# A change to a kernel

A Trainium2 kernel in Tile for eight cores. Each change is traced through the code before it is run; then its result is given, and at the end why.

## The inputs

From the reference program:

~~~python
kernel_name = 'mk_macaron_d1_jaxref_r8_138754'
~~~

The reference program's inputs, by name, type and shape, before any split over the cores:

~~~text
L0_attn_x: bfloat16 [2, 1024, 128]
L0_attn_Wq: bfloat16 [128, 128]
L0_attn_bq: bfloat16 [128]
L0_attn_Wk: bfloat16 [128, 1024]
L0_attn_bk: bfloat16 [1024]
L0_attn_Wv: bfloat16 [128, 1024]
L0_attn_bv: bfloat16 [1024]
L0_attn_Wo: bfloat16 [1024, 128]
L0_attn_bo: bfloat16 [128]
L0_attn_Wc: bfloat16 [8, 64]
L0_ffn_group_centroids: bfloat16 [8, 128]
L0_ffn_expert_centroids: bfloat16 [32, 128]
L0_ffn_bias: bfloat16 [32]
L0_ffn_wg: bfloat16 [32, 128, 256]
L0_ffn_wu: bfloat16 [32, 128, 256]
L0_ffn_wd: bfloat16 [32, 256, 128]
L0_ffn_sg: bfloat16 [128, 256]
L0_ffn_su: bfloat16 [128, 256]
L0_ffn_sd: bfloat16 [256, 128]
~~~

## The kernel

This version passes the check below.

~~~python
import contextlib
import numpy as np
import concourse.bass as bass
from concourse import mybir
F32 = mybir.dt.float32
BF = mybir.dt.bfloat16
AF = mybir.ActivationFunctionType
OP = mybir.AluOpType
AX = mybir.AxisListType
R8 = ("core_a", "core_b", "hbm")
GROUPS = [list(range(8))]
E, G, H, D = 32, 8, 256, 128
CAP = 320
def input_shard_spec():
    return {
        "L0_attn_x": (None, R8, None),
        "L0_attn_Wq": (None, R8),
        "L0_attn_bq": (R8,),
        "L0_attn_Wk": (None, R8),
        "L0_attn_Wv": (None, R8),
    }
def kernel(tc, ins, outs):
    nc = tc.nc
    st = contextlib.ExitStack()
    with st:
        st.enter_context(tc.manual_schedule(engines={mybir.EngineType.PE, mybir.EngineType.DVE}))
        clock = [0.0]
        chains = []
        def spawn(gen, delay=0.0):
            chains.append([clock[0] + delay, gen])
        nested = [False]
        def tick(dt):
            clock[0] += dt
            if nested[0]:
                return
            nested[0] = True
            due = [c for c in chains if c[0] <= clock[0]]
            for c in due:
                with tc.high_priority():
                    lat = next(c[1], None)
                if lat is None:
                    chains.remove(c)
                else:
                    c[0] = clock[0] + lat
            nested[0] = False
        def drain(gen):
            if nested[0]:
                for _ in gen:
                    pass
                chains[:] = [c for c in chains if c[1] is not gen]
            while any(c[1] is gen for c in chains):
                tick(0.25)
        cst = st.enter_context(tc.sbuf_pool(name="cst", bufs=1))
        sb = st.enter_context(tc.sbuf_pool(name="sb", bufs=1))
        ps = st.enter_context(tc.psum_pool(name="ps", bufs=1))
        dram = st.enter_context(tc.tile_pool(name="dram", bufs=3, space=bass.MemoryType.DRAM))
        def psA(name, shape=(128, 512), dt=F32):
            return ps.tile(list(shape), dt, name=name, tag="A", bufs=6)
        def psX(name, shape, dt=F32):
            return ps.tile(list(shape), dt, name=name, tag="X", bufs=2)
        def after(dmas, mm):
            for d in dmas:
                tc.add_manual_dep(d.ins, mm.ins.name, mybir.DependencyInfo(
                    mybir.DependencyClass.Sync, mybir.DependencyReason.DATA), reason="pace the weight loads")
        x_bf = cst.tile([128, 2, D], BF, name="x_bf")
        cent_bf = cst.tile([G + E, D], BF, name="cent_bf")
        sgu = cst.tile([128, 2, H], BF, name="sgu")
        bias_bf = cst.tile([128, E], BF, name="bias_bf")
        nc.sync.dma_start(out=x_bf[:], in_=ins["L0_attn_x"].rearrange("b p d -> p b d"))
        nc.scalar.dma_start(out=cent_bf[0:G, :], in_=ins["L0_ffn_group_centroids"][:, :])
        nc.sync.dma_start(out=cent_bf[G:, :], in_=ins["L0_ffn_expert_centroids"][:, :])
        nc.scalar.dma_start(out=bias_bf[:], in_=ins["L0_ffn_bias"][:].unsqueeze(0).broadcast_to([128, E]))
        nc.sync.dma_start(out=sgu[:, 0, :], in_=ins["L0_ffn_sg"][:, :])
        nc.sync.dma_start(out=sgu[:, 1, :], in_=ins["L0_ffn_su"][:, :])
        wg = cst.tile([128, E, H], BF, name="wg")
        wu = cst.tile([128, E, H], BF, name="wu")
        wd = cst.tile([128, E, 2, D], BF, name="wd")
        sd = cst.tile([128, 2, D], BF, name="sd")
        warm = cst.tile([128, 512], BF, name="warm")
        nc.vector.memset(warm[:], 0.0)
        dum = cst.tile([128, 1], F32, name="dum")
        nc.vector.memset(dum[:], 0.0)
        nc.scalar.activation(out=dum[:], in_=dum[:], func=AF.Silu)
        pwm = psA("pwm")
        def warmup(n):
            for _ in range(n):
                nc.tensor.matmul(pwm[:], lhsT=warm[:, 0:128], rhs=warm[:], start=True, stop=True)
        def wload(c0, c1):
            a = nc.sync.dma_start(out=wg[:, c0:c1, :], in_=ins["L0_ffn_wg"][c0:c1].rearrange("e d h -> d e h"))
            b = nc.sync.dma_start(out=wu[:, c0:c1, :], in_=ins["L0_ffn_wu"][c0:c1].rearrange("e d h -> d e h"))
            return [a, b]
        def wdload(c0, c1):
            return [nc.sync.dma_start(
                out=wd[:, c0:c1, :, :], in_=ins["L0_ffn_wd"][c0:c1].rearrange("e (p j) d -> p e j d", j=2))]
        wload(0, 2)
        wload(2, 4)
        wload(4, 8)
        nc.sync.dma_start(out=sd[:], in_=ins["L0_ffn_sd"].rearrange("(p j) d -> p j d", j=2))
        wload(8, 12)
        wload(12, 16)
        wload(16, 20)
        tab = np.zeros((8, 8, 128), np.float32)
        for r in range(8):
            tab[r, :r, :] = 1.0
        tabd = nc.inline_tensor(tab)
        rmask = cst.tile([8, 128], F32, name="rmask")
        pid = nc.sync.partition_id()
        nc.sync.dma_start(out=rmask[:], in_=tabd[bass.ds(pid, 1), :, :].rearrange("o k m -> (o k) m"))
        idb = cst.tile([128, 128], BF, name="idb")
        idf = cst.tile([128, 128], F32, name="idf")
        for t in (idb, idf):
            nc.gpsimd.memset(t[:], 0.0)
            nc.gpsimd.affine_select(out=t[:], in_=t[:], compare_op=OP.not_equal, fill=1.0, base=0,
                                    pattern=[[-1, 128]], channel_multiplier=1)
        cpow = cst.tile([128, 2], F32, name="cpow")
        nc.vector.memset(cpow[:], -0.5)
        ones_bf = cst.tile([128, 128], BF, name="ones_bf")
        nc.vector.memset(ones_bf[:], 1.0)
        ones8 = cst.tile([8, 128], F32, name="ones8")
        nc.vector.memset(ones8[:], 1.0)
        tri = cst.tile([128, 128], BF, name="tri")
        x0 = sb.tile([128, 2, D], F32, name="x0")
        def ln_stats(xt, bs, nm):
            n = len(bs)
            s6 = sb.tile([128, n, 6], F32, name="s6" + nm)
            mv = sb.tile([128, n, 2], F32, name="mv" + nm)
            rstd = sb.tile([128, n], F32, name="rstd" + nm)
            ve = sb.tile([128, n], F32, name="ve" + nm)
            for k, b in enumerate(bs):
                nc.vector.bn_stats(out=s6[:, k, :], in_=xt[:, b, :])
            for k, b in enumerate(bs):
                nc.vector.bn_aggr(out=mv[:, k, :], in_=s6[:, k, :])
            nc.vector.tensor_scalar(out=ve[:], in0=mv[:, :, 1], scalar1=1e-5, scalar2=None, op0=OP.add)
            nc.gpsimd.tensor_tensor(out=rstd[:], in0=ve[:], in1=cpow[:, 0:n], op=OP.pow)
            return mv, rstd
        ch = cst.tile([128, G + E], BF, name="ch")
        cl = cst.tile([128, G + E], BF, name="cl")
        def centroids():
            n = G + E
            c6 = sb.tile([n, 6], F32, name="c6")
            cmv = sb.tile([n, 2], F32, name="cmv")
            cn = sb.tile([n, D], F32, name="cn")
            css = sb.tile([n, 1], F32, name="css")
            crn = sb.tile([n, 1], F32, name="crn")
            nc.vector.bn_stats(out=c6[:], in_=cent_bf[:])
            nc.vector.bn_aggr(out=cmv[:], in_=c6[:])
            nc.vector.scalar_tensor_tensor(out=css[:], in0=cmv[:, 0:1], scalar=cmv[:, 0:1], in1=cmv[:, 1:2], op0=OP.mult, op1=OP.add)
            nc.vector.tensor_scalar(out=css[:], in0=css[:], scalar1=float(D), scalar2=1e-24, op0=OP.mult, op1=OP.max)
            nc.gpsimd.tensor_tensor(out=crn[:], in0=css[:], in1=cpow[0:n, 0:1], op=OP.pow)
            yield
            nc.vector.tensor_scalar(out=cn[:], in0=cent_bf[:], scalar1=cmv[:, 0:1], scalar2=crn[:], op0=OP.subtract, op1=OP.mult)
            pc = psA("pc", [128, n])
            nc.tensor.transpose(pc[:], cn[:], idf[0:n, 0:n])
            nc.scalar.copy(out=ch[:], in_=pc[:])
            nc.vector.tensor_tensor(out=cl[:], in0=pc[:], in1=ch[:], op=OP.subtract)
        class Moe:
            def __init__(self, xt, bs, nm, n_early, n_pe, chunks, prior=None, src=None):
                self.n_pe, self.chunks = n_pe, chunks
                self.xt, self.bs, self.nm, self.n_early, self.prior = xt, bs, nm, n_early, prior
                self.src = xt if src is None else src
                self.n = len(bs)
                self.W = 128 * self.n
                self.misc = psA
                self.acc = {}
                self.nacc = {b: 0 for b in bs}
            def stats(self):
                nm, n, W, xt = self.nm, self.n, self.W, self.src
                self.mv, self.rstd = ln_stats(xt, self.bs, nm)
                if xt is x_bf:
                    pr = psA("pr" + nm, [128, n, 128], BF)
                    for k, b in enumerate(self.bs):
                        nc.tensor.transpose(pr[:, k, :], xt[:, b, :], idb[:])
                    self.sT = [sb.tile([128, W], BF, name="xr" + nm)]
                    nc.scalar.copy(out=self.sT[0][:], in_=pr[:].rearrange("p k t -> p (k t)"))
            def normed(self):
                nm, n, W, xt, mv, rstd = self.nm, self.n, self.W, self.src, self.mv, self.rstd
                raw = xt is x_bf
                dt = BF if raw else F32
                xh = sb.tile([128, n, D], dt, name="xh" + nm)
                for k, b in enumerate(self.bs):
                    nc.vector.tensor_scalar(out=xh[:, k, :], in0=xt[:, b, :], scalar1=mv[:, k, 0:1],
                                            scalar2=rstd[:, k:k + 1], op0=OP.subtract, op1=OP.mult)
                self.xh = xh
            def turned(self):
                nm, n, W, xh = self.nm, self.n, self.W, self.xh
                raw = self.src is x_bf
                dt = BF if raw else F32
                ident = idb if raw else idf
                self.xT = sb.tile([128, W], BF, name="xT" + nm)
                pT = psA("pT" + nm, [128, n, 128], dt)
                for k in range(n):
                    nc.tensor.transpose(pT[:, k, :], xh[:, k, :], ident[:])
                pTf = pT[:].rearrange("p k t -> p (k t)")
                nc.scalar.copy(out=self.xT[:], in_=pTf)
                if not raw:
                    xTl = sb.tile([128, W], BF, name="xTl" + nm)
                    nc.vector.tensor_tensor(out=xTl[:], in0=pTf, in1=self.xT[:], op=OP.subtract)
                    self.sT = [self.xT, xTl]
            def inverse(self):
                nm, n, mv, rstd = self.nm, self.n, self.mv, self.rstd
                raw = self.src is x_bf
                n2 = sb.tile([128, n], F32, name="n2" + nm)
                self.inv = sb.tile([128, n], F32, name="inv" + nm)
                nc.gpsimd.tensor_tensor(out=n2[:], in0=rstd[:], in1=rstd[:], op=OP.mult)
                nc.gpsimd.tensor_tensor(out=n2[:], in0=n2[:], in1=mv[:, :, 1], op=OP.mult)
                nc.gpsimd.tensor_scalar(out=n2[:], in0=n2[:], scalar1=float(D), scalar2=1e-24, op0=OP.mult, op1=OP.max)
                nc.gpsimd.tensor_tensor(out=self.inv[:], in0=n2[:], in1=cpow[:, 0:n], op=OP.pow)
                if raw:
                    nc.gpsimd.tensor_tensor(out=self.inv[:], in0=self.inv[:], in1=rstd[:], op=OP.mult)
            def scores(self):
                nm, n = self.nm, self.n
                psc = self.misc("psc" + nm, [128, n, G + E])
                for k in range(n):
                    pairs = [(self.sT[0], ch), (self.sT[0], cl)] + [(t, ch) for t in self.sT[1:]]
                    for q, (t, c) in enumerate(pairs):
                        nc.tensor.matmul(psc[:, k, :], lhsT=t[:, k * 128:(k + 1) * 128], rhs=c[:],
                                         start=(q == 0), stop=(q == len(pairs) - 1))
                self.psc = psc
            def select(self):
                nm, n, sc = self.nm, self.n, self.psc
                t8 = sb.tile([128, n, 8], F32, name="t8" + nm)
                pen = sb.tile([128, n, G], F32, name="pen" + nm)
                bp = sb.tile([128, n, E], F32, name="bp" + nm)
                mk = sb.tile([128, n, E], F32, name="mk" + nm)
                e8 = sb.tile([128, n, 8], F32, name="e8" + nm)
                msk = sb.tile([128, n, E], BF, name="msk" + nm)
                self.msk = msk
                for k in range(n):
                    nc.vector.max(out=t8[:, k, :], in_=sc[:, k, 0:G])
                for k in range(n):
                    nc.vector.tensor_scalar(out=pen[:, k, :], in0=sc[:, k, 0:G], scalar1=t8[:, k, 3:4], scalar2=-1e9,
                                            op0=OP.is_lt, op1=OP.mult)
                for k in range(n):
                    nc.vector.tensor_tensor(
                        out=bp[:, k, :].rearrange("p (g q) -> p g q", q=4),
                        in0=bias_bf[:].rearrange("p (g q) -> p g q", q=4),
                        in1=pen[:, k, :].unsqueeze(2).broadcast_to([128, G, 4]), op=OP.add)
                for k in range(n):
                    nc.vector.scalar_tensor_tensor(out=mk[:, k, :], in0=sc[:, k, G:], scalar=self.inv[:, k:k + 1],
                                                   in1=bp[:, k, :], op0=OP.mult, op1=OP.add)
                for k in range(n):
                    nc.vector.max(out=e8[:, k, :], in_=mk[:, k, :])
                for k in range(n):
                    nc.vector.tensor_scalar(out=msk[:, k, :], in0=mk[:, k, :], scalar1=e8[:, k, 3:4], scalar2=None, op0=OP.is_ge)
                self.mk, self.e8 = mk, e8
            def count(self):
                nm, n, msk, mk, e8 = self.nm, self.n, self.msk, self.mk, self.e8
                pct = self.misc("pct" + nm, [1, n * E])
                nc.tensor.matmul(pct[:], lhsT=ones_bf[:, 0:1], rhs=msk[:].rearrange("p k e -> p (k e)"), start=True, stop=True)
                cnt = sb.tile([1, n * E], F32, name="cnt" + nm)
                self.cnts = sb.tile([8, n * E], F32, name="cnts" + nm)
                nc.vector.tensor_copy(out=cnt[:], in_=pct[:])
                with tc.collective(replica_groups=GROUPS, shared_outs=[self.cnts[:]], sems=1) as cc:
                    (recv,) = cc.sems
                    inc = cc.remote_dma_broadcast_einops(self.cnts[:], cnt[:], remote_sem=recv, repeat="R p f -> S (R p) f")
                    cc.wait_inc(recv, inc, acquire=[self.cnts[:]])
                nb = sb.tile([128, n], F32, name="nb" + nm)
                nc.gpsimd.tensor_scalar(out=nb[:], in0=e8[:, :, 0], scalar1=-0.5, scalar2=None, op0=OP.mult)
                th = sb.tile([128, n, E], F32, name="th" + nm)
                for k in range(n):
                    nc.scalar.activation(out=th[:, k, :], in_=mk[:, k, :], func=AF.Tanh, scale=0.5, bias=nb[:, k:k + 1])
                om = sb.tile([128, n, E], F32, name="om" + nm)
                self.exs = sb.tile([128, n, E], F32, name="exs" + nm)
                nc.gpsimd.tensor_scalar(out=om[:], in0=th[:], scalar1=-1.0, scalar2=1.0, op0=OP.mult, op1=OP.add)
                nc.gpsimd.tensor_scalar(out=th[:], in0=th[:], scalar1=1.0, scalar2=None, op0=OP.add)
                yield 1.4
                nc.vector.reciprocal(out=om[:], in_=om[:])
                nc.gpsimd.tensor_tensor(out=th[:], in0=th[:], in1=om[:], op=OP.mult)
                nc.gpsimd.tensor_tensor(out=self.exs[:], in0=th[:], in1=msk[:], op=OP.mult)
            def position(self):
                nm, n, W = self.nm, self.n, self.W
                pos = self.misc("pos" + nm, [128, n, E])
                for k, b in enumerate(self.bs):
                    mms = [(tri[:], self.msk[:, k, :]), (rmask[:], self.cnts[:, k * E:(k + 1) * E])]
                    if b == 1:
                        first = self.cnts[:, 0:E] if n == 2 else self.prior.cnts[:, 0:E]
                        mms.append((ones8[:], first))
                    for q, (l, r) in enumerate(mms):
                        self.pos_mm = nc.tensor.matmul(pos[:, k, :], lhsT=l, rhs=r, start=(q == 0), stop=(q == len(mms) - 1))
                self.pos = pos
                if self is A:
                    after(wdload(12, 20) + wdload(0, 4), self.pos_mm)
            def weigh(self):
                nm, n, pos = self.nm, self.n, self.pos
                fl = lambda t: t[:].rearrange("p k e -> p (k e)")
                den = sb.tile([128, n], F32, name="den" + nm)
                gk = sb.tile([128, n, E], F32, name="gk" + nm)
                gate = sb.tile([128, n, E], BF, name="gate" + nm)
                nc.vector.tensor_reduce(out=den[:], in_=self.exs[:], axis=AX.X, op=OP.add)
                nc.vector.reciprocal(out=den[:], in_=den[:])
                nc.vector.scalar_tensor_tensor(out=fl(gk), in0=fl(pos), scalar=float(CAP), in1=fl(self.exs), op0=OP.is_lt, op1=OP.mult)
                nc.vector.tensor_tensor(out=gate[:], in0=gk[:], in1=den[:].unsqueeze(2).broadcast_to([128, n, E]), op=OP.mult)
                self.gate = gate
            def gates(self):
                nm, n, W, gate = self.nm, self.n, self.W, self.gate
                e0, nk = self.n_early, self.n_pe
                self.gb = sb.tile([128, E, W], BF, name="gb" + nm, tag="gb%d" % n, bufs=3 - n)
                per = 512 // W
                for e in range(e0, e0 + nk, per):
                    pg = psA("pgb", [128, per, W])
                    for k in range(per):
                        for t in range(n):
                            nc.tensor.matmul(pg[:, k, t * 128:(t + 1) * 128],
                                             lhsT=gate[:, t, e + k:e + k + 1].broadcast_to([128, 128]), rhs=idb[:], start=True, stop=True)
                    nc.scalar.copy(out=self.gb[:, e:e + per, :], in_=pg[:])
                pgt = self.misc("pgt" + nm, [E, n, 128], BF)
                for k in range(n):
                    nc.tensor.transpose(pgt[:, k, :], gate[:, k, :], idb[:])
                gT = sb.tile([E, W], BF, name="gT" + nm)
                nc.vector.tensor_copy(out=gT[:], in_=pgt[:].rearrange("e k t -> e (k t)"))
                gd = dram.tile([E, W], BF, name="gd" + nm)
                nc.sync.dma_start(out=gd[:], in_=gT[:])
                reads = []
                for c, step in self.chunks:
                    reads.append(nc.sync.dma_start(out=self.gb[:, c:c + step, :],
                                      in_=gd[c:c + step, :].unsqueeze(0).broadcast_to([128, step, W])))
                if self is A:
                    after(wdload(4, 8) + wload(20, 24) + wdload(20, 24) + wdload(8, 12) + wload(24, 28) + wdload(24, 28)
                          + wload(28, 32) + wdload(28, 32), reads[0])
            def up(self, es, c0, c1, evac_u=False):
                w = c1 - c0
                m = len(es)
                N = m * 2 * w
                pgt = psA("pg")
                put = psA("pu")
                pg = pgt[:, 0:N].rearrange("p (e j t) -> p e j t", e=m, j=2)
                pu = put[:, 0:N].rearrange("p (e j t) -> p e j t", e=m, j=2)
                gated = es[0] is not None and es[0] >= self.n_early
                xg = None
                if gated:
                    xg = sb.tile([128, m, w], BF, name="xg", bufs=6)
                    e0 = es[0]
                    nc.gpsimd.tensor_tensor(out=xg[:], in0=self.xT[:, c0:c1].unsqueeze(1).broadcast_to([128, m, w]),
                                            in1=self.gb[:, e0:e0 + m, c0:c1], op=OP.mult)
                for k, e in enumerate(es):
                    wv_ = (sgu[:, 0, :] if e is None else wg[:, e, :]).rearrange("p (q j) -> p j q", j=2)
                    for j in range(2):
                        nc.tensor.matmul(pg[:, k, j, :], lhsT=wv_[:, j, :], rhs=self.xT[:, c0:c1], start=True, stop=True)
                for k, e in enumerate(es):
                    wv_ = (sgu[:, 1, :] if e is None else wu[:, e, :]).rearrange("p (q j) -> p j q", j=2)
                    for j in range(2):
                        self.last = nc.tensor.matmul(pu[:, k, j, :], lhsT=wv_[:, j, :],
                                                     rhs=(xg[:, k, :] if gated else self.xT[:, c0:c1]), start=True, stop=True)
                def post():
                    s = sb.tile([128, 512], BF, name="s", bufs=4)
                    nc.scalar.activation(out=s[:, 0:N], in_=pgt[:, 0:N], func=AF.Silu)
                    if es[0] is None or gated:
                        h = sb.tile([128, 512], BF, name="h", bufs=6)
                    else:
                        h = sb.tile([128, 512], BF, name="hraw", bufs=20)
                    uin = put
                    if evac_u:
                        uin = sb.tile([128, 512], BF, name="u", bufs=4)
                        nc.scalar.copy(out=uin[:, 0:N], in_=put[:, 0:N])
                    nc.vector.tensor_tensor(out=h[:, 0:N], in0=s[:, 0:N], in1=uin[:, 0:N], op=OP.mult)
                    return h[:, 0:N].rearrange("p (e j t) -> p e j t", e=m, j=2)
                return post
            def gate_h(self, es, h, c0, c1):
                w = c1 - c0
                m = len(es)
                if True:
                    hg = sb.tile([128, m, 2, w], BF, name="hg", bufs=4)
                    for k, e in enumerate(es):
                        nc.vector.tensor_tensor(out=hg[:, k], in0=h[:, k],
                                                in1=self.gb[:, e, c0:c1].unsqueeze(1).broadcast_to([128, 2, w]), op=OP.mult)
                    return hg
            def down(self, es, h, c0, c1):
                w = c1 - c0
                for k, e in enumerate(es):
                    for j in range(2):
                        wj = sd[:, j, :] if e is None else wd[:, e, j, :]
                        for t in range(w // 128):
                            b = self.bs[c0 // 128 + t]
                            if b not in self.acc:
                                self.acc[b] = psX("acc" + self.nm, [128, 128])
                            n = self.nacc[b]
                            mm = nc.tensor.matmul(self.acc[b][:], lhsT=h[:, k, j, t * 128:(t + 1) * 128], rhs=wj,
                                             start=(n == 0), stop=(n == 2 * (E + 1) - 1))
                            self.nacc[b] += 1
                            self.last = mm
            def finish(self, b, xo):
                nc.vector.scalar_tensor_tensor(out=xo, in0=self.acc[b][:], scalar=0.5, in1=self.xt[:, b, :], op0=OP.mult, op1=OP.add)
            def chain(self):
                self.stats()
                yield 1.1
                self.normed()
                self.inverse()
                yield 0.25
                self.turned()
                yield 0.6
                yield from self.routing()
            def routing(self):
                self.scores()
                yield 0.2
                self.select()
                yield 1.6
                yield from self.count()
                yield 2.2
                self.position()
                yield 0.25
                self.weigh()
                yield 0.4
                self.gates()
        x1 = sb.tile([128, 2, D], F32, name="x1")
        NA = 12
        NJ = 20
        A = Moe(x0, [0, 1], "a", n_early=NA, n_pe=4, chunks=[(16, 4), (0, 4), (4, 8), (20, 12)], src=x_bf)
        class Stream:
            def __init__(self):
                self.wait, self.acts, self.nu = [], [], 0
            def act(self, lag):
                while len(self.wait) > lag:
                    M, es, post, c0, c1, keep = self.wait.pop(0)
                    h = post()
                    if keep is not None:
                        keep(es, h)
                    else:
                        self.acts.append((M, es, h, c0, c1))
            def downs(self, lag):
                while len(self.acts) > lag:
                    M, es, h, c0, c1 = self.acts.pop(0)
                    M.down(es, h, c0, c1)
                    for b in M.bs:
                        if M.nacc.get(b) == 2 * (E + 1):
                            del M.nacc[b]
                            M.done(b)
                    tick(0.26 if len(es) * (c1 - c0) > 128 else 0.13)
            def unit(self, M, es, c0, c1, keep=None, dt=0.53):
                self.nu += 1
                post = M.up(es, c0, c1, evac_u=(self.nu % 2 == 0))
                self.wait.append((M, es, post, c0, c1, keep))
                tick(dt)
                self.act(1)
            def early(self, M, lst, n, c0, c1):
                for _ in range(min(n, len(lst))):
                    es, h = lst.pop(0)
                    self.acts.append((M, es, M.gate_h(es, h, c0, c1), c0, c1))
            def flush(self):
                self.act(0)
                yield 0.9
                while self.acts:
                    self.downs(len(self.acts) - 1)
                    yield 0.1
        warmup(18)
        A.stats()
        cen = centroids()
        next(cen)
        warmup(4)
        A.normed()
        A.turned()
        for _ in cen:
            pass
        A.inverse()
        nc.gpsimd.tensor_copy(out=x0[:], in_=x_bf[:])
        nc.gpsimd.affine_select(out=tri[:], in_=ones_bf[:], compare_op=OP.is_gt, fill=0.0, base=0,
                                pattern=[[1, 128]], channel_multiplier=-1)
        S = Stream()
        early = [[], []]
        def keep_a(es, h):
            for b in range(2):
                early[b].append((es, h[:, :, :, b * 128:(b + 1) * 128]))
        S.unit(A, [None], 0, 256)
        spawn(A.routing())
        tick(0)
        for e in range(NA):
            S.unit(A, [e], 0, 256, keep=keep_a, dt=0.7)
        while not hasattr(A, "gb"):
            tick(0.25)
        for e in range(NA, NJ):
            S.unit(A, [e], 0, 256)
            if e >= NA + 2:
                for b in range(2):
                    S.early(A, early[b], 1, b * 128, (b + 1) * 128)
            S.downs(4)
        wk = cst.tile([128, 128], BF, name="wk")
        wv = cst.tile([128, 128], BF, name="wv")
        wq = cst.tile([128, 16], BF, name="wq")
        bq = cst.tile([128, 2], BF, name="bq")
        wo = cst.tile([128, 8, D], BF, name="wo")
        bvT = cst.tile([128, 8], BF, name="bvT")
        bo = cst.tile([1, D], BF, name="bo")
        wcbd = cst.tile([128, 128], BF, name="wcbd")
        kw = cst.tile([128, 128], BF, name="kw")
        wqp = cst.tile([128, 2, 128], BF, name="wqp")
        bqp = cst.tile([128, 2], F32, name="bqp")
        kb = cst.tile([128, 1], F32, name="kb")
        bob = cst.tile([128, D], F32, name="bob")
        vsb = cst.tile([128, 16, 2, 65], BF, name="vsb")
        onef = cst.tile([1, 128], F32, name="onef")
        nc.gpsimd.memset(wcbd[:], 0.0)
        nc.gpsimd.memset(bq[:], 0.0)
        def attn_loads(mm):
            def ld(**kw):
                after([nc.sync.dma_start(**kw)], mm)
            with nc.allow_non_contiguous_dma(reason="small weights"):
                ld(out=wk[:], in_=ins["L0_attn_Wk"][:, :])
                ld(out=wv[:], in_=ins["L0_attn_Wv"][:, :])
                ld(out=wq[:], in_=ins["L0_attn_Wq"][:, :])
                ld(out=wo[:], in_=ins["L0_attn_Wo"].rearrange("(r k) d -> k r d", k=128))
                ld(out=bvT[:], in_=ins["L0_attn_bv"].rearrange("(r k) -> k r", k=128))
                ld(out=bo[:], in_=ins["L0_attn_bo"][:].unsqueeze(0))
                for h in range(2):
                    ld(out=wcbd[64 * h:64 * h + 64, 32 * h:32 * h + 8], in_=ins["L0_attn_Wc"].rearrange("d l -> l d"))
                    ld(out=bq[32 * h:32 * h + 8, h:h + 1], in_=ins["L0_attn_bq"][8 * h:8 * h + 8].unsqueeze(1))
        def attn_setup():
            nc.gpsimd.memset(wqp[:], 0.0)
            nc.gpsimd.memset(vsb[:, :, :, 64:65], 1.0)
            nc.gpsimd.memset(kb[:], 0.0)
            nc.gpsimd.memset(onef[:], 1.0)
            for h in range(2):
                nc.gpsimd.tensor_copy(out=wqp[:, h, 32 * h:32 * h + 8], in_=wq[:, 8 * h:8 * h + 8])
            nc.gpsimd.tensor_copy(out=bqp[:], in_=bq[:])
            pw = psA("pw", [128, 128], BF)
            nc.tensor.transpose(pw[:], wk[:], idb[:])
            wkT = sb.tile([128, 128], BF, name="wkT")
            nc.scalar.copy(out=wkT[:], in_=pw[:])
            yield 0.6
            pk = psA("pk", [128, 128])
            nc.tensor.matmul(pk[:], lhsT=wkT[:], rhs=wcbd[:], start=True, stop=True)
            nc.scalar.copy(out=kw[:], in_=pk[:])
            yield 0.3
            pb = psA("pb", [1, 128])
            for r in range(8):
                nc.tensor.matmul(pb[:], lhsT=bvT[:, r:r + 1], rhs=wo[:, r, :], start=(r == 0), stop=(r == 7))
            br = sb.tile([1, 128], F32, name="br")
            nc.vector.tensor_tensor(out=br[:], in0=pb[:], in1=bo[:], op=OP.add)
            yield 0.6
            pbb = psA("pbb", [128, 128])
            nc.tensor.matmul(pbb[:], lhsT=onef[:], rhs=br[:], start=True, stop=True)
            nc.scalar.copy(out=bob[:], in_=pbb[:])
        hT = [cst.tile([128, 128], BF, name=f"hT{b}") for b in range(2)]
        hA = [cst.tile([128, 8, 128], BF, name=f"hA{b}") for b in range(2)]
        x1b = sb.tile([128, 2, D], F32, name="x1b")
        def gather_h(b):
            A.finish(b, x1[:, b, :])
            mv, rstd = ln_stats(x1, [b], f"h{b}")
            yield 1.9
            xh = sb.tile([128, D], BF, name="xhb", bufs=2)
            nc.vector.tensor_scalar(out=xh[:], in0=x1[:, b, :], scalar1=mv[:, 0, 0:1],
                                    scalar2=rstd[:, 0:1], op0=OP.subtract, op1=OP.mult)
            yield 0.25
            pT = psA("pTb", [128, 128], BF)
            nc.tensor.transpose(pT[:], xh[:], idb[:])
            nc.vector.tensor_copy(out=hT[b][:], in_=pT[:])
            with tc.collective(replica_groups=GROUPS, shared_outs=[hA[b][:]], sems=1) as cc:
                (recv,) = cc.sems
                inc = cc.remote_dma_broadcast_einops(hA[b][:], hT[b][:], remote_sem=recv, repeat="R p f -> S p R f")
                cc.wait_inc(recv, inc, acquire=[hA[b][:]])
        gather = [gather_h(b) for b in range(2)]
        A.done = lambda b: spawn(gather[b])
        attn_loads(A.last)
        for b in range(2):
            c0, c1 = b * 128, (b + 1) * 128
            for e in range(NJ, E, 2):
                S.unit(A, [e, e + 1], c0, c1)
                S.early(A, early[b], 2 if e == NJ + 2 else 1, c0, c1)
                S.downs(3)
                if b == 1 and e == NJ + 4:
                    spawn(attn_setup())
            S.early(A, early[b], 99, c0, c1)
        qm = [cst.tile([128, 8, 2, 128], BF, name=f"qm{b}") for b in range(2)]
        kt = [cst.tile([128, 1024], BF, name=f"kt{b}") for b in range(2)]
        yT = [cst.tile([128, 1024], BF, name=f"yT{b}") for b in range(2)]
        yTr = [cst.tile([128, 8, 128], BF, name=f"yTr{b}") for b in range(2)]
        def proj(b, c):
            hf = hA[b][:].rearrange("p r t -> p (r t)")
            cs = slice(c * 512, (c + 1) * 512)
            for h in range(2):
                pq = psA("pq")
                nc.tensor.matmul(pq[:], lhsT=wqp[:, h, :], rhs=hf[:, cs], start=True, stop=True)
                qo = qm[b][:, c * 4:c * 4 + 4, h, :]
                qi = pq[:].rearrange("p (i t) -> p i t", i=4)
                if h == 0 and b == 0 and c == 0:
                    nc.scalar.activation(out=qo, in_=qi, func=AF.Identity, bias=bqp[:, h:h + 1])
                else:
                    nc.vector.tensor_scalar(out=qo, in0=qi, scalar1=bqp[:, h:h + 1], scalar2=None, op0=OP.add)
            pkk = psA("pkk")
            nc.tensor.matmul(pkk[:], lhsT=kw[:], rhs=hf[:, cs], start=True, stop=True)
            if b == 0 and c == 0:
                nc.scalar.activation(out=kt[b][:, cs], in_=pkk[:], func=AF.Identity, bias=kb[:])
            else:
                nc.vector.tensor_scalar(out=kt[b][:, cs], in0=pkk[:], scalar1=kb[:], scalar2=None, op0=OP.add)
            pv = psA("pv", [128, 4, 2, 64])
            for jj in range(4):
                j8 = c * 4 + jj
                nc.tensor.matmul(pv[:, jj, :, :].rearrange("p h l -> p (h l)"), lhsT=hf[:, j8 * 128:(j8 + 1) * 128],
                                 rhs=wv[:], start=True, stop=True)
            nc.vector.tensor_copy(out=vsb[:, b * 8 + c * 4:b * 8 + c * 4 + 4, :, 0:64], in_=pv[:])
            tick(1.0)
        def attend(b, then, mids):
            blocks = [(i, j) for i in range(8) for j in range(i + 1)]
            where = {}
            todo = list(range(8))
            late = []
            def finish(i):
                while len(late) >= 2:
                    drain(late[0])
                pyx = psX("py", [128, 512])
                py = pyx[:, 0:130].rearrange("p (h c) -> p h c", h=2)
                for h in range(2):
                    for j in range(i + 1):
                        pt, q = where[i, j]
                        nc.tensor.matmul(py[:, h, :], lhsT=pt[:, q, h, :], rhs=vsb[:, b * 8 + j, h, :],
                                         start=(j == 0), stop=(j == i))
                rs = sb.tile([128, 2], F32, name="rs", bufs=3)
                nc.vector.reciprocal(out=rs[:], in_=py[:, :, 64])
                ys = sb.tile([128, 2, 64], BF, name="ys", bufs=3)
                nc.vector.tensor_tensor(out=ys[:], in0=py[:, :, 0:64], in1=rs[:].unsqueeze(2).broadcast_to([128, 2, 64]), op=OP.mult)
                def turn():
                    pyt = pyx[:, 256:320].bitcast(BF)
                    nc.tensor.transpose(pyt, ys[:].rearrange("p h l -> p (h l)"), idb[:])
                    nc.vector.tensor_copy(out=yT[b][:, i * 128:(i + 1) * 128], in_=pyt)
                    late.pop(0)
                    if i == 7:
                        spawn(then)
                        yield 0
                    yield from ()
                late.append(turn())
                spawn(late[-1], 1.0)
                tick(0.09 * (i + 1))
            nch = len(blocks) // 2
            LAG = 4
            for c in range(nch + LAG):
                if c < nch:
                    blk = blocks[c * 2:(c + 1) * 2]
                    pS = psA("pS", [128, 2, 256])
                    pt = sb.tile([128, 2, 2, 128], BF, name="pt", bufs=16)
                    for q, (i, j) in enumerate(blk):
                        where[i, j] = (pt, q)
                        nc.tensor.matmul(pS[:, q, :], lhsT=kt[b][:, j * 128:(j + 1) * 128],
                                         rhs=qm[b][:, i, :, :].rearrange("p h t -> p (h t)"), start=True, stop=True)
                    nc.scalar.activation(out=pt[:].rearrange("p n h t -> p n (h t)"), in_=pS[:], func=AF.Exp, scale=0.125)
                    for q, (i, j) in enumerate(blk):
                        if i == j:
                            nc.gpsimd.affine_select(out=pt[:, q, :, :], in_=pt[:, q, :, :], compare_op=OP.is_ge, fill=0.0,
                                                    base=0, pattern=[[0, 2], [1, 128]], channel_multiplier=-1)
                    tick(0.27)
                if c in mids:
                    mids[c]()
                done = (c - LAG + 1) * 2
                while todo and (todo[0] + 1) * (todo[0] + 2) // 2 <= done:
                    finish(todo.pop(0))
        def exchange_y(b):
            with tc.collective(replica_groups=GROUPS, shared_outs=[yTr[b][:]], sems=1) as cc:
                (recv,) = cc.sems
                inc = cc.remote_dma_broadcast_einops(yTr[b][:], yT[b][:].rearrange("p (s f) -> p s f", s=8), remote_sem=recv,
                                                     rearrange="R p S f -> S p R f")
                cc.wait_inc(recv, inc, acquire=[yTr[b][:]])
        x2 = sb.tile([128, 2, D], F32, name="x2")
        def out_proj(b):
            pa = psA("pao", [128, 128])
            for r in range(8):
                nc.tensor.matmul(pa[:], lhsT=yTr[b][:, r, :], rhs=wo[:, r, :], start=(r == 0), stop=(r == 7))
            return pa
        x3 = sb.tile([128, 2, D], BF, name="x3")
        xall = [cst.tile([128, 8, 128], BF, name=f"xall{b}") for b in range(2)]
        NE = [16, 16]
        CH = [(24, 8), (0, 16)]
        C = [Moe(x2, [0], "c", n_early=NE[0], n_pe=8, chunks=CH)]
        C.append(Moe(x2, [1], "d", n_early=NE[1], n_pe=8, chunks=CH, prior=C[0]))
        def prep(b):
            exchange_y(b)
            nc.gpsimd.tensor_tensor(out=x1b[:, b, :], in0=x1[:, b, :], in1=bob[:], op=OP.add)
            yield 2.6
            pa = out_proj(b)
            yield 0.5
            nc.vector.tensor_tensor(out=x2[:, b, :], in0=pa[:], in1=x1b[:, b, :], op=OP.add)
            yield from C[b].chain()
        def second():
            while gather[1] in [c[1] for c in chains] or S.acts:
                tick(0.25)
            proj(1, 0)
        prep0, prep1 = prep(0), prep(1)
        drain(gather[0])
        spawn(S.flush())
        tick(0)
        nc.scalar.activation(out=dum[:], in_=dum[:], func=AF.Exp)
        proj(0, 0)
        attend(0, prep0, {1: lambda: proj(0, 1), 13: second})
        attend(1, prep1, {1: lambda: proj(1, 1)})
        def emit_out(b):
            with tc.collective(replica_groups=GROUPS, shared_outs=[xall[b][:]], sems=1) as cc:
                (recv,) = cc.sems
                inc = cc.remote_dma_broadcast_einops(xall[b][:], x3[:, b, :], remote_sem=recv, repeat="R p f -> S p R f")
                cc.wait_inc(recv, inc, acquire=[xall[b][:]])
            nc.sync.dma_start(out=outs[0][b].rearrange("(r p) d -> p r d", r=8), in_=xall[b][:])
        for M, b in ((C[0], 0), (C[1], 1)):
            M.done = lambda b, M=M: (M.finish(b, x3[:, b, :]), emit_out(b))
        nc_early = [[], []]
        for b in range(2):
            M = C[b]
            while not hasattr(M, "mk"):
                tick(0.25)
            lst = nc_early[b]
            keep = lambda es, h, lst=lst: lst.append((es, h))
            S.unit(M, [None], 0, 128)
            for e in range(0, M.n_early, 2):
                S.unit(M, [e, e + 1], 0, 128, keep=keep)
                S.downs(max(0, 2 - e // 2))
            while not hasattr(M, "gb"):
                tick(0.25)
            for e in range(M.n_early, E, 2):
                S.unit(M, [e, e + 1], 0, 128)
                if e >= M.n_early + 2:
                    S.early(M, lst, 1, 0, 128)
                S.downs(3)
            S.early(M, lst, 99, 0, 128)
        for _ in S.flush():
            pass
~~~

## The check

Each version is built for the chip and then run in the instruction-level simulator with its race detector on. The run must end, and the outputs must be finite and agree with the reference within bounds. A version can fail by a data race, a semaphore race, a deadlock, NaN or inf, wrong values, a read of memory that it has not written, or a refusal by the build. The simulator fills memory that was never written with NaN and refuses most reads of bytes that still belong to an earlier tile. Tile gives a tile its slot at its first write; tiles of one tag take their slots in the order in which the code first writes them, while other ready work may be reordered; a deadlock over slots is found when the kernel is built.

## Change 1, to the kernel above

~~~diff
--- before.py
+++ after.py
@@ -159,6 +159,8 @@
                 self.xt, self.bs, self.nm, self.n_early, self.prior = xt, bs, nm, n_early, prior
                 self.src = xt if src is None else src
                 self.n = len(bs)
+                self.slow = 1.0
+                self.ngated = 0
                 self.W = 128 * self.n
                 self.misc = psA
                 self.acc = {}
@@ -201,9 +203,9 @@
                 raw = self.src is x_bf
                 n2 = sb.tile([128, n], F32, name="n2" + nm)
                 self.inv = sb.tile([128, n], F32, name="inv" + nm)
-                nc.gpsimd.tensor_tensor(out=n2[:], in0=rstd[:], in1=rstd[:], op=OP.mult)
-                nc.gpsimd.tensor_tensor(out=n2[:], in0=n2[:], in1=mv[:, :, 1], op=OP.mult)
-                nc.gpsimd.tensor_scalar(out=n2[:], in0=n2[:], scalar1=float(D), scalar2=1e-24, op0=OP.mult, op1=OP.max)
+                nc.vector.tensor_tensor(out=n2[:], in0=rstd[:], in1=rstd[:], op=OP.mult)
+                nc.vector.scalar_tensor_tensor(out=n2[:], in0=n2[:], scalar=float(D), in1=mv[:, :, 1], op0=OP.mult, op1=OP.mult)
+                nc.vector.tensor_scalar(out=n2[:], in0=n2[:], scalar1=1e-24, scalar2=None, op0=OP.max)
                 nc.gpsimd.tensor_tensor(out=self.inv[:], in0=n2[:], in1=cpow[:, 0:n], op=OP.pow)
                 if raw:
                     nc.gpsimd.tensor_tensor(out=self.inv[:], in0=self.inv[:], in1=rstd[:], op=OP.mult)
@@ -246,7 +248,9 @@
             def count(self):
                 nm, n, msk, mk, e8 = self.nm, self.n, self.msk, self.mk, self.e8
                 pct = self.misc("pct" + nm, [1, n * E])
-                nc.tensor.matmul(pct[:], lhsT=ones_bf[:, 0:1], rhs=msk[:].rearrange("p k e -> p (k e)"), start=True, stop=True)
+                mm = nc.tensor.matmul(pct[:], lhsT=ones_bf[:, 0:1], rhs=msk[:].rearrange("p k e -> p (k e)"), start=True, stop=True)
+                if self is A:
+                    after(wdload(12, 16) + wdload(0, 4), mm)
                 cnt = sb.tile([1, n * E], F32, name="cnt" + nm)
                 self.cnts = sb.tile([8, n * E], F32, name="cnts" + nm)
                 nc.vector.tensor_copy(out=cnt[:], in_=pct[:])
@@ -267,6 +271,10 @@
                 nc.vector.reciprocal(out=om[:], in_=om[:])
                 nc.gpsimd.tensor_tensor(out=th[:], in0=th[:], in1=om[:], op=OP.mult)
                 nc.gpsimd.tensor_tensor(out=self.exs[:], in0=th[:], in1=msk[:], op=OP.mult)
+                yield 1.0
+                self.den = sb.tile([128, n], F32, name="den" + nm)
+                nc.vector.tensor_reduce(out=self.den[:], in_=self.exs[:], axis=AX.X, op=OP.add)
+                nc.vector.reciprocal(out=self.den[:], in_=self.den[:])
             def position(self):
                 nm, n, W = self.nm, self.n, self.W
                 pos = self.misc("pos" + nm, [128, n, E])
@@ -279,15 +287,13 @@
                         self.pos_mm = nc.tensor.matmul(pos[:, k, :], lhsT=l, rhs=r, start=(q == 0), stop=(q == len(mms) - 1))
                 self.pos = pos
                 if self is A:
-                    after(wdload(12, 20) + wdload(0, 4), self.pos_mm)
+                    after(wdload(16, 20) + wdload(4, 8), self.pos_mm)
             def weigh(self):
                 nm, n, pos = self.nm, self.n, self.pos
                 fl = lambda t: t[:].rearrange("p k e -> p (k e)")
-                den = sb.tile([128, n], F32, name="den" + nm)
+                den = self.den
                 gk = sb.tile([128, n, E], F32, name="gk" + nm)
                 gate = sb.tile([128, n, E], BF, name="gate" + nm)
-                nc.vector.tensor_reduce(out=den[:], in_=self.exs[:], axis=AX.X, op=OP.add)
-                nc.vector.reciprocal(out=den[:], in_=den[:])
                 nc.vector.scalar_tensor_tensor(out=fl(gk), in0=fl(pos), scalar=float(CAP), in1=fl(self.exs), op0=OP.is_lt, op1=OP.mult)
                 nc.vector.tensor_tensor(out=gate[:], in0=gk[:], in1=den[:].unsqueeze(2).broadcast_to([128, n, E]), op=OP.mult)
                 self.gate = gate
@@ -315,7 +321,7 @@
                     reads.append(nc.sync.dma_start(out=self.gb[:, c:c + step, :],
                                       in_=gd[c:c + step, :].unsqueeze(0).broadcast_to([128, step, W])))
                 if self is A:
-                    after(wdload(4, 8) + wload(20, 24) + wdload(20, 24) + wdload(8, 12) + wload(24, 28) + wdload(24, 28)
+                    after(wload(20, 24) + wdload(8, 12) + wdload(20, 24) + wload(24, 28) + wdload(24, 28)
                           + wload(28, 32) + wdload(28, 32), reads[0])
             def up(self, es, c0, c1, evac_u=False):
                 w = c1 - c0
@@ -330,7 +336,9 @@
                 if gated:
                     xg = sb.tile([128, m, w], BF, name="xg", bufs=6)
                     e0 = es[0]
-                    nc.gpsimd.tensor_tensor(out=xg[:], in0=self.xT[:, c0:c1].unsqueeze(1).broadcast_to([128, m, w]),
+                    eng = nc.vector if self.ngated < 2 else nc.gpsimd
+                    self.ngated += 1
+                    eng.tensor_tensor(out=xg[:], in0=self.xT[:, c0:c1].unsqueeze(1).broadcast_to([128, m, w]),
                                             in1=self.gb[:, e0:e0 + m, c0:c1], op=OP.mult)
                 for k, e in enumerate(es):
                     wv_ = (sgu[:, 0, :] if e is None else wg[:, e, :]).rearrange("p (q j) -> p j q", j=2)
@@ -381,21 +389,22 @@
             def finish(self, b, xo):
                 nc.vector.scalar_tensor_tensor(out=xo, in0=self.acc[b][:], scalar=0.5, in1=self.xt[:, b, :], op0=OP.mult, op1=OP.add)
             def chain(self):
+                slow = self.slow
                 self.stats()
-                yield 1.1
+                yield 1.1 * slow
                 self.normed()
+                yield 0.25 * slow
+                self.turned()
                 self.inverse()
-                yield 0.25
-                self.turned()
-                yield 0.6
+                yield 0.6 * slow
                 yield from self.routing()
             def routing(self):
                 self.scores()
                 yield 0.2
                 self.select()
-                yield 1.6
+                yield 1.6 * self.slow
                 yield from self.count()
-                yield 2.2
+                yield 1.2 * self.slow
                 self.position()
                 yield 0.25
                 self.weigh()
@@ -404,7 +413,7 @@
         x1 = sb.tile([128, 2, D], F32, name="x1")
         NA = 12
         NJ = 20
-        A = Moe(x0, [0, 1], "a", n_early=NA, n_pe=4, chunks=[(16, 4), (0, 4), (4, 8), (20, 12)], src=x_bf)
+        A = Moe(x0, [0, 1], "a", n_early=NA, n_pe=8, chunks=[(0, 4), (4, 8), (20, 4), (24, 8)], src=x_bf)
         class Stream:
             def __init__(self):
                 self.wait, self.acts, self.nu = [], [], 0
@@ -574,19 +583,20 @@
                     nc.scalar.activation(out=qo, in_=qi, func=AF.Identity, bias=bqp[:, h:h + 1])
                 else:
                     nc.vector.tensor_scalar(out=qo, in0=qi, scalar1=bqp[:, h:h + 1], scalar2=None, op0=OP.add)
+                yield 0.5
             pkk = psA("pkk")
             nc.tensor.matmul(pkk[:], lhsT=kw[:], rhs=hf[:, cs], start=True, stop=True)
             if b == 0 and c == 0:
                 nc.scalar.activation(out=kt[b][:, cs], in_=pkk[:], func=AF.Identity, bias=kb[:])
             else:
                 nc.vector.tensor_scalar(out=kt[b][:, cs], in0=pkk[:], scalar1=kb[:], scalar2=None, op0=OP.add)
+            yield 0.5
             pv = psA("pv", [128, 4, 2, 64])
             for jj in range(4):
                 j8 = c * 4 + jj
                 nc.tensor.matmul(pv[:, jj, :, :].rearrange("p h l -> p (h l)"), lhsT=hf[:, j8 * 128:(j8 + 1) * 128],
                                  rhs=wv[:], start=True, stop=True)
             nc.vector.tensor_copy(out=vsb[:, b * 8 + c * 4:b * 8 + c * 4 + 4, :, 0:64], in_=pv[:])
-            tick(1.0)
         def attend(b, then, mids):
             blocks = [(i, j) for i in range(8) for j in range(i + 1)]
             where = {}
@@ -595,6 +605,10 @@
             def finish(i):
                 while len(late) >= 2:
                     drain(late[0])
+                if i == 1:
+                    while fl in [c[1] for c in chains] or S.acts:
+                        tick(0.1)
+                    tick(0.1)
                 pyx = psX("py", [128, 512])
                 py = pyx[:, 0:130].rearrange("p (h c) -> p h c", h=2)
                 for h in range(2):
@@ -657,7 +671,9 @@
         NE = [16, 16]
         CH = [(24, 8), (0, 16)]
         C = [Moe(x2, [0], "c", n_early=NE[0], n_pe=8, chunks=CH)]
+        C[0].slow = 1.2
         C.append(Moe(x2, [1], "d", n_early=NE[1], n_pe=8, chunks=CH, prior=C[0]))
+        C[1].slow = 1.5
         def prep(b):
             exchange_y(b)
             nc.gpsimd.tensor_tensor(out=x1b[:, b, :], in0=x1[:, b, :], in1=bob[:], op=OP.add)
@@ -667,17 +683,25 @@
             nc.vector.tensor_tensor(out=x2[:, b, :], in0=pa[:], in1=x1b[:, b, :], op=OP.add)
             yield from C[b].chain()
         def second():
+            yield from proj(0, 1)
             while gather[1] in [c[1] for c in chains] or S.acts:
-                tick(0.25)
-            proj(1, 0)
+                yield 0.5
+            yield 2.6
+            yield from proj(1, 0)
+            yield from proj(1, 1)
         prep0, prep1 = prep(0), prep(1)
         drain(gather[0])
-        spawn(S.flush())
+        fl = S.flush()
+        spawn(fl)
         tick(0)
         nc.scalar.activation(out=dum[:], in_=dum[:], func=AF.Exp)
-        proj(0, 0)
-        attend(0, prep0, {1: lambda: proj(0, 1), 13: second})
-        attend(1, prep1, {1: lambda: proj(1, 1)})
+        for _ in proj(0, 0):
+            pass
+        sec = second()
+        spawn(sec)
+        attend(0, prep0, {})
+        drain(sec)
+        attend(1, prep1, {})
         def emit_out(b):
             with tc.collective(replica_groups=GROUPS, shared_outs=[xall[b][:]], sems=1) as cc:
                 (recv,) = cc.sems
~~~

### Trace

1. The hunks in order.
- `Moe.__init__`: new attributes `slow` and `ngated`.
- `inverse`: three products move from `nc.gpsimd` to `nc.vector`, touching n2, rstd and mv.
- `count`: keeps `mm` and hangs `wdload(12, 16) + wdload(0, 4)` on it; a new yield of 1.0, then `self.den`.
- `position`: its loads become `wdload(16, 20) + wdload(4, 8)`. `weigh`: uses `self.den`.
- `gates`: the late load list loses `wdload(4, 8)`.
- `up`: the first two gated units of each Moe make xg on `nc.vector`.
- `chain` and `routing`: delays are scaled, `inverse` follows `turned`, and 2.2 becomes 1.2.
- `A`: n_pe=8 with new chunks (tag A banks, gb).
- `proj`: becomes a generator with yields.
- `finish(1)`: waits for `fl` (tag X).
- C: `slow` is 1.2 and 1.5.
- `second`: a spawned chain that runs proj(0,1), proj(1,0) and proj(1,1); `mids` is empty.

2. `inverse`. `scalar_tensor_tensor(out=n2, in0=n2, scalar=float(D), in1=mv[:, :, 1])` gives rstd²·D·var, then max 1e-24. The old order gave the same up to rounding. All operands are fp32 in SBUF, starting at partition 0, so VectorE may take them. rstd comes from GpSimd, and DVE waits on it through Tile. `inv` is read first in `select`. `chain` calls `inverse` before `routing`, and A calls it before `spawn(A.routing())`. Equal values, written in time.

3. Is every slice of wd, wg and wu still loaded once? wd: 12-16 and 0-4 in count, 16-20 and 4-8 in position, 8-12, 20-24, 24-28 and 28-32 in gates; that makes 0-32. wg/wu: 0-20 at the start, then 20-24, 24-28 and 28-32. Downs start only after `while not hasattr(A, "gb")`, and `unit(A,[20,21])` comes later still, so the loads precede the reads in code. The new dependency points from a DMA to the count matmul, which reads only `msk` and `ones_bf`, and nothing placed before it on PE reads these wd slices, since the downs come later; no cycle forms.

4. `den`. It is written in `count` after `self.exs`, in fp32, and `yield from self.count()` finishes before `position` and `weigh`. The name is created once per Moe, so there is no second tile under it.

5. gb coverage for A. `range(12, 20, 2)` fills experts 12..19 from PE, two per pgb. The chunks are 0-4, 4-12, 20-24 and 24-32. Together they are 0..31 without a gap. The first gated unit e=12 reads gb[12], filled by ScalarE.

6. Can four pgb tiles plus pgt jam tag A (6 slots)? Clock from `spawn(A.routing())`: scores 0, select at 0.7 (due 0.2), count at 2.8 (due 2.3), reciprocal at 4.2, den at 5.6 (due 5.2), position at 7.0 (due 6.8), weigh at 7.7, gates at 8.4. That is inside the tick of unit e=11. Rounding at 4.2 could shift it into the idle loop instead.

In the unit e=11 case `wait` holds units 10 and 11, four unevacuated tiles. From a free pool, two slots remain, and each pgb is freed by its own ScalarE copy. Supposing instead strict rotation, pgb 3 and 4 need unit 10's pg and pu, and pgt needs unit 11's pg. Unit [None] has nu=1, so e=10 has nu=12, which is even: `evac_u` is true and both its tiles are released by ScalarE alone. ScalarE is not in the manually ordered engine set `{PE, DVE}`, so those instructions may go ahead. Unit 11's pg is released by Silu. DVE, whose `gT` copy is waiting on pgt, is not needed. In the idle-loop case `wait` holds one unit and only pgt would need its pg, again Silu. No cycle either way.

7. xg on `nc.vector`: inputs are xT (broadcast) and gb, bf16 SBUF at partition 0; output is bf16 SBUF. In DVE order it stands after `gate`, and the gb copy it waits for needs PE work that follows `gate` only. For C, e=16 and e=18 lie in the PE range 16..23. No wait goes backwards.

8. Is `proj(0,1)` emitted before attend(0) reads its results? Let `spawn(sec)` be at clock 0. Ticks of 0.27 follow each chunk. c=0: tick to 0.27, h=0 of qm, next due 0.77. c=2: 0.81, h=1, next due 1.31. c=4: 1.35, kt columns 512.., next due 1.85. Extra time from `downs` in the flush chain only brings these earlier. Blocks are listed by i, so (4,0) is index 10, chunk 5: it reads qm[0][:,4], written at c=0 and c=2. Block (4,4) is index 14, chunk 7: kt was written by c=4. `finish(4)` needs `done >= 15`, so c=11, and reads vsb 4; pv is emitted well before, at the first tick past 1.85. PE and DVE keep code order, and Tile sees each as an ordinary read after write.

9. Tag X has two slots. acc of block 0 is freed by `A.finish(0)`, since `drain(gather[0])` runs first. py for i=0 takes that slot at c=4. py for i=1 needs acc of block 1, freed by `A.finish(1)` in gather[1]. Is that emitted before py 1? `finish(1)` loops `while fl in [...] or S.acts: tick(0.1)`. `flush` first does `act(0)`, so no unit stays in `wait`; the last down calls `M.done(1)`, which spawns gather[1]. `fl` then yields 0.1 and is removed on a later tick, and gather[1] is due on that next tick; one more tick follows. So `A.finish(1)` precedes. The loop runs at top level (`nested[0]` False), so it ends. `fl` resolves to the kernel's variable, assigned before `attend` is called; the lambda `fl` in `weigh` is local. In attend(1) both conditions are already false.

10. `second` for block 1. It yields 0.5 while gather[1] is pending or acts remain. The down that empties `acts` spawns gather[1] within the same call, so no gap lets it through early. proj(1,0) and proj(1,1) then read hA[1], written by gather[1]'s collective with `acquire=[hA[b][:]]`. `drain(sec)` finishes both before attend(1). Each proj piece evacuates its bank right behind its matmuls, so interleaving with pS leaves no tag A tile held across a yield. vsb rows for b=1 are 8..15, apart from those of attend(0).

11. The turn chains of attend(0) for i=6 and 7 are due 1.0 after their spawns. attend(1) reaches its first py at c=4, 1.35 later, so both X slots are released. prep0 starts once turn(7) has run, with yT[0] complete. The slower C delays only move emission; `hasattr(M, "mk")` and `"gb"` guard the uses. C[1]'s `prior.cnts` comes from C[0], which starts a whole attend pass earlier. The collectives keep separate buffers, in one static order on all cores.

12. Weighing. No step left a fault. The riskiest new access is chunk 5's read of qm[0][:,4] from the interleaved proj(0,1), covered by the steps at 0.27 and 0.81. Next is py of i=1 over acc's slot, covered by `while fl in [c[1] for c in chains] or S.acts`. The remaining doubt is slot pressure in tag A around the longer `gates`, which closed under both slot disciplines. The forecast is that the version passes.

Verdict before the run: it passes the check (chance of passing: 86 in 100).

### Result

The version passed the check.

## Why change 1 passed

A near version deadlocked:

~~~text
concourse.bass_interp.DeadlockException: Deadlock detected!
Tile py_1127 (needed by I-1128, InstMatmult from kernel.py::613) is waiting for a slot of tag 'X' of pool 'ps' (bufs=2); all of that tag's slots are held by acca_525, py_1111.
If the tiles on a line above must be live at the same time, raise bufs= for their tag or give some of them another tag.
Core 0, ins I-1129, InstMatmult from kernel.py::613 deadlocked waiting for instruction I-1128, InstMatmult from kernel.py::613 to start in instruction I-1129
Core 0, ins I-1130, InstMatmult from kernel.py::613 deadlocked waiting for instruction I-1129, InstMatmult from kernel.py::613 to start in instruction I-1130
[cut]
~~~

From that version to this one:

~~~diff
--- before.py
+++ after.py
@@ -606,4 +606,8 @@
                 while len(late) >= 2:
                     drain(late[0])
+                if i == 1:
+                    while fl in [c[1] for c in chains] or S.acts:
+                        tick(0.1)
+                    tick(0.1)
                 pyx = psX("py", [128, 512])
                 py = pyx[:, 0:130].rearrange("p (h c) -> p h c", h=2)
@@ -688,5 +692,6 @@
         prep0, prep1 = prep(0), prep(1)
         drain(gather[0])
-        spawn(S.flush())
+        fl = S.flush()
+        spawn(fl)
         tick(0)
         nc.scalar.activation(out=dum[:], in_=dum[:], func=AF.Exp)
~~~

The weakest place is tag X of pool `ps`: two slots, shared by A's two accumulators and the `py` tiles. PE and DVE are in `manual_schedule`, so their code order is fixed. `finish(0)` takes block 0's slot, since `A.finish(0)`, the first line of `gather[0]`, is emitted before `drain(gather[0])` returns. `finish(1)` needs block 1's slot, freed by the last `downs` and then `A.finish(1)`.

The change removes `tick(1.0)` from `proj`. With it, proj(0,0) and proj(0,1) let all four pending down groups be emitted by chunk c=1, and `A.finish(1)` at c=2's tick. Without it, a hand count gives three groups emitted when `finish(1)` comes at c=5, one left.

That is the near version's message: `py_1127` waits while `acca_525` (block 1's accumulator, as block 0's was already freed) and `py_1111` hold both slots. What would free either stands later in PE and DVE order: the last downs and `A.finish(1)`, or py 0's transpose and the copy out of it in `turn`.

In the version that passed, `while fl in [c[1] for c in chains] or S.acts:` emits those downs first, and the ticks run `gather[1]`, whose first line is `A.finish(1, ...)`. The deciding rule, that a slot is not freed by work placed behind the waiting matmul in a fixed engine order, or by work that depends on it, comes from the code and the message. Tile finds the near fault while building, so nothing reaches a chip.

The trace in hindsight. The forecast was right. Step 9 decided it: it named the shared X slots, asked whether `A.finish(1)` is emitted before py 1, and closed it with the added loop and extra tick. Its counts hold on recount: pgb for 12..19 in four tiles, (4,0) at index 10 in chunk 5, `finish(4)` at c=11, first py of attend(1) after 1.35. Step 6 rested its second case on a supposed strict rotation; the pass settles that tag A does not jam in this build, not which slot rule applies. Step 12 placed the read of qm above the X slot, though the near version broke at the X slot.

To carry over. When a change removes pacing ticks from a kernel with a fixed PE and DVE order, check for each later tile of a shared PSUM tag that the instructions freeing its slot are emitted before its first matmul.
